# Down-projection weight loads and splits moved earlier in the sweep, with four load semaphores, and the token-number write on the vector engine re-expressed

A Trainium2 kernel in raw Bass, reviewed for correctness before it was run.

## The reference

~~~python
import numpy as np
import jax
import jax.numpy as jnp
def _softmax(x, axis=-1):
    return jax.nn.softmax(x, axis=axis)
def _gelu(x):
    return jax.nn.gelu(x, approximate=True)
def _silu(x):
    return jax.nn.silu(x)
def _sigmoid(x):
    return jax.nn.sigmoid(x)
def _layernorm(x, axis=-1, eps=1e-05):
    m = jnp.mean(x, axis=axis, keepdims=True)
    v = jnp.var(x, axis=axis, keepdims=True)
    return (x - m) / jnp.sqrt(v + eps)
def _scatter_add(tgt, idx, src, axis=0):
    return tgt.at[idx].add(src)
def _segment_sum(src, seg, n):
    return jax.ops.segment_sum(src, seg, n)
kernel_name = 'mk_xattn_ffn_d1_seqx_r4_d671fd'
def setup_inputs(seed: int=0):
    np.random.seed(seed)
    _w = jnp.asarray
    def _rec_inputs():
        import jax
        import jax.numpy as jnp
        _rk = jax.random.key(seed)
        x = -0.000125 + 0.9999 * jax.random.normal(jax.random.fold_in(_rk, 1), (64, 128, 512), jnp.float32)
        _lenS = 128 - jax.random.randint(jax.random.fold_in(_rk, 7), (64,), 0, max(1, 128 // 4) + 1, jnp.int32)
        _lenS2 = 128 - jax.random.randint(jax.random.fold_in(_rk, 8), (64,), 0, max(1, 128 // 4) + 1, jnp.int32)
        _ctx_2048P = jax.random.normal(jax.random.fold_in(_rk, 11), (64, 16, 512), jnp.float32)
        _ctx_2048c = jax.random.dirichlet(jax.random.fold_in(_rk, 511), 0.3 * jnp.ones((16,), jnp.float32), (64, 128))
        _ctx_2048t = jnp.einsum('bsk,bkd->bsd', _ctx_2048c, _ctx_2048P)
        _ctx_2048t = _ctx_2048t * jax.lax.rsqrt(jnp.mean(jnp.square(_ctx_2048t)) + 1e-12) * 0.953939
        ctx_2048 = -0.000514642 + 1.00011 * (_ctx_2048t + 0.3 * jax.random.normal(jax.random.fold_in(_rk, 611), (64, 128, 512), jnp.float32))
        _validS = jnp.arange(128)[None, :] < _lenS[:, None]
        _validS2 = jnp.arange(128)[None, :] < _lenS2[:, None]
        _causal = jnp.tril(jnp.ones((128, 128), dtype=bool))
        mask_BxS2_bk0 = jnp.logical_not(jnp.broadcast_to(_validS2[:, :], (64, 128)))
        return (x, ctx_2048, mask_BxS2_bk0)
    x, ctx_2048, mask_BxS2_bk0 = _rec_inputs()
    def _L0_xattn_setup():
        import jax, jax.numpy as jnp
        import numpy as np
        key = jax.random.key(seed)
        k1, k2, k3 = jax.random.split(key, 3)
        B, S, D, M = (8, 512, 512, 128)
        hidden_states = jax.random.normal(k1, (B, S, D), dtype=jnp.float32)
        memory_tokens = jax.random.normal(k2, (B, M, D), dtype=jnp.float32)
        memory_mask = jax.random.randint(k3, (B, M), 0, 2).astype(jnp.bool_)
        return {'hidden_states': hidden_states, 'memory_tokens': memory_tokens, 'memory_mask': memory_mask}
    _L0_xattn_all = _L0_xattn_setup()
    _L0_xattn_in = {k: v for k, v in _L0_xattn_all.items() if k in ()}
    del _L0_xattn_all
    def _L0_ffn_setup():
        import jax, jax.numpy as jnp
        import numpy as np
        B, S, H = (4, 512, 512)
        E = 8
        F = H // E
        TOPK = 2
        LORA_R = 16
        LORA_SCALE = 1.0
        key = jax.random.key(seed)
        ks = jax.random.split(key, 7)
        x = jax.random.normal(ks[0], (B, S, H), dtype=jnp.float32)
        G = jax.random.normal(ks[1], (H, E), dtype=jnp.float32)
        gate_w = jax.random.normal(ks[2], (E, F, H), dtype=jnp.float32) * np.float32(np.sqrt(2.0 / H))
        up_w = jax.random.normal(ks[3], (E, F, H), dtype=jnp.float32) * np.float32(np.sqrt(2.0 / H))
        down_w = jax.random.normal(ks[4], (E, H, F), dtype=jnp.float32) * np.float32(np.sqrt(2.0 / F))
        lora_A = jax.random.normal(ks[5], (E, LORA_R, H), dtype=jnp.float32) * np.float32(np.sqrt(2.0 / H))
        lora_B = jax.random.normal(ks[6], (E, H, LORA_R), dtype=jnp.float32) * np.float32(np.sqrt(2.0 / LORA_R))
        return {'x': x, 'G': G, 'gate_w': gate_w, 'up_w': up_w, 'down_w': down_w, 'lora_A': lora_A, 'lora_B': lora_B}
    _L0_ffn_all = _L0_ffn_setup()
    _L0_ffn_in = {k: v for k, v in _L0_ffn_all.items() if k in ('G', 'gate_w', 'up_w', 'down_w', 'lora_A', 'lora_B')}
    del _L0_ffn_all
    return {'x': x, 'ctx_2048': ctx_2048, 'mask_BxS2_bk0': mask_BxS2_bk0, 'L0_ffn_G': _L0_ffn_in['G'], 'L0_ffn_gate_w': _L0_ffn_in['gate_w'], 'L0_ffn_up_w': _L0_ffn_in['up_w'], 'L0_ffn_down_w': _L0_ffn_in['down_w'], 'L0_ffn_lora_A': _L0_ffn_in['lora_A'], 'L0_ffn_lora_B': _L0_ffn_in['lora_B']}
def reference(x, ctx_2048, mask_BxS2_bk0, L0_ffn_G, L0_ffn_gate_w, L0_ffn_up_w, L0_ffn_down_w, L0_ffn_lora_A, L0_ffn_lora_B):
    import jax
    import jax.numpy as jnp
    def _L0_xattn_ref(hidden_states, memory_tokens, memory_mask):
        import jax, jax.numpy as jnp
        import numpy as np
        B, S, D = hidden_states.shape
        scale = 1.0 / jnp.sqrt(jnp.asarray(D, hidden_states.dtype))
        scores = jnp.einsum('bsd,bmd->bsm', hidden_states, memory_tokens) * scale
        neg_inf = jnp.asarray(-1e+30, scores.dtype)
        scores = jnp.where(memory_mask[:, None, :], scores, neg_inf)
        attn = jax.nn.softmax(scores, axis=-1)
        readout = jnp.einsum('bsm,bmd->bsd', attn, memory_tokens)
        valid_b = jnp.any(memory_mask, axis=-1)
        out = jnp.where(valid_b[:, None, None], readout, jnp.zeros_like(readout))
        return out
    def _L0_ffn_ref(x, G, gate_w, up_w, down_w, lora_A, lora_B):
        import jax, jax.numpy as jnp
        import numpy as np
        B, S, H = (4, 512, 512)
        E = 8
        F = H // E
        TOPK = 2
        LORA_R = 16
        LORA_SCALE = 1.0
        scores = jax.nn.softmax(jnp.einsum('bsh,he->bse', x, G), axis=-1)
        value, indices = jax.lax.top_k(scores, TOPK)
        onehot = jax.nn.one_hot(indices, E, dtype=value.dtype)
        w = jnp.einsum('bsk,bske->bse', value, onehot)
        gate = jax.nn.silu(jnp.einsum('bsh,efh->bsef', x, gate_w))
        up = jnp.einsum('bsh,efh->bsef', x, up_w)
        gated = gate * up
        out = jnp.einsum('bsef,bse,ehf->bsh', gated, w, down_w)
        lr = jnp.einsum('bsh,erh->bser', x, lora_A)
        out = out + LORA_SCALE * jnp.einsum('bser,bse,ehr->bsh', lr, w, lora_B)
        return out
    x = x + _L0_xattn_ref(_layernorm(x, axis=-1), ctx_2048, mask_BxS2_bk0)
    x = x + _L0_ffn_ref(_layernorm(x, axis=-1), L0_ffn_G, L0_ffn_gate_w, L0_ffn_up_w, L0_ffn_down_w, L0_ffn_lora_A, L0_ffn_lora_B)
    return x
_drawn_inputs = setup_inputs
def setup_inputs(seed=0):
    import zlib
    import numpy as np
    out = dict(_drawn_inputs(seed))
    spreads = {}
    factors = {}
    for name, (base, spread) in spreads.items():
        noise = np.random.default_rng([zlib.crc32(name.encode()), seed]).standard_normal(out[name].shape)
        drawn = base * np.exp(spread * noise) if base else spread * noise
        out[name] = jnp.asarray(drawn.astype(out[name].dtype))
    for name, factor in factors.items():
        out[name] = (out[name] * factor).astype(out[name].dtype)
    return out
~~~

## The kernel before

This version passed the check below.

Parts that the change does not touch are left out, as marked.

~~~python
from contextlib import ExitStack
import numpy as np
import concourse.bass as bass
from concourse import mybir
F32 = mybir.dt.float32
F32R = mybir.dt.float32r
BF16 = mybir.dt.bfloat16
I32 = mybir.dt.int32
U32 = mybir.dt.uint32
U8 = mybir.dt.uint8
ALU = mybir.AluOpType
ACT = mybir.ActivationFunctionType
AX = mybir.AxisListType
B, S, D = 64, 128, 512
P = 128
KD = D // P
E, FE, R = 8, 64, 16
TOK = B * S
EPS = 1e-5
BIG = 1e30
SCALE = 1.0 / np.sqrt(float(D))
TB = 4
NB = B // TB
EP = E - 1
REGION = TOK + 2 * P
PADS = [REGION * e + P for e in range(EP)]
FIRST = [at + P for at in PADS]
NOWHERE = EP * REGION
ROWS = NOWHERE + P
XW, SHIFT, RSTD, W1, ROW1, W2, ROW2, TOKEN = 520, 512, 513, 514, 515, 516, 517, 518
ZW = D + XW
NQ = TOK // P + EP - 1
GU = 2 * FE + R
WE = KD * GU
Q = FE // 2
KG = 3 * Q
assert 2 * R == Q
BA = 11
KA = TB * BA - (EP - 1)
COVER = TB * BA + 2 * EP
KEPT = 64
GB, EB = 4, 3
assert E <= 1 << EB
GROUPS = [range(at, min(at + GB, hi)) for lo, hi in ((0, KA), (KA, NQ)) for at in range(lo, hi, GB)]
EARLY_GROUPS = -(-KA // GB)
assert COVER <= NQ
GP = 32
SEG = 3 * E
SWEEP = B + 2
WARM = 44, 12
SUMS_AT = sorted([*range(TB * 2 + 3, B, TB), TB * 5 + 1, TB * 9 + 1])
assert len(SUMS_AT) == 2 * E
ADDED_AT = [t + 1 if t % TB == TB - 1 else t for t in SUMS_AT]
TICKS = 2 * NQ + 3
TALLY, EARLY_TABLE = TB * BA + 4, TB * BA + 10
RANKED, SHARED, PACE, TABLE, SKIP = 1, 5, 3, 27, 34
RX, RC, RE = 11, 6, 16
assert RC % 2 == 0
CG, CT = D, D + E
CW = CT + KD * (S + E)
RO, RS = 9, 12
RI = RO + RS
IDENT, BEFORE, BASE, ROW0, LAST0, IOTA, NEXT, PART, SIGN, LOW, IDS, STRIPS, PACK = np.cumsum(
    [0, P, P, 2 * E, 2 * E, 2 * E, E, SEG, 1, 1, 1, TB, 2 * E]).tolist()
NCONST = PACK + len(GROUPS)
def xattn_moe(nc, x, cc, mask, wg, dn, g, consts, out):
    with ExitStack() as stack:
        def sb_of(held, name, shape, dt=F32):
            return held.enter_context(nc.sbuf_tensor(name, [P] + shape, dt))
        def sb(name, shape, dt=F32):
            return sb_of(stack, name, shape, dt)
        def sem(name):
            return stack.enter_context(nc.semaphore(name))
        def bank(name):
            return stack.enter_context(nc.psum_tensor(name, [P, 512], F32))
        bank0, bank1, bank2, bank3 = (bank(f"bank{i}") for i in range(4))
        rd_ps = [stack.enter_context(nc.psum_tensor(f"rd{i}", [P, 1024], F32)) for i in range(2)]
        RD, RG = 256, 768
        xT_ps, sc_ps, pT_ps, rt_ps = bank0, bank1, bank2, bank3
        GMEAN, TABLES, OVER, PROD, STRIP = 128, (64, 256), 448, 0, 128
        hT_ps, gu_ps = (bank0, bank1), (bank2, rd_ps[0][:, 512:1024])
# ... lines 82 to 99 left out
        Z = 16
# ... lines 101 to 105 left out
        bounds, over = sb("bounds", [2, SEG + 1]), sb("over", [2])
        lanes, skip = sb("lanes", [2, COVER - KA], BF16), sb("skip", [2, COVER - KA], I32)
        expert, table, first_row = sb("expert", [2]), sb("table", [4]), sb("first_row", [2, NQ], I32)
        packed = sb("packed", [2, len(GROUPS)], I32)
        with ExitStack() as sweep:
            dn_hi = sb_of(sweep, "dn_hi", [2, D])
            x_sb = sb_of(sweep, "x_sb", [RX, D + E])
            cc_sb = sb_of(sweep, "cc_sb", [RC, CW])
            mask_sb, any_sb = sb_of(sweep, "mask_sb", [S], U8), sb_of(sweep, "any_sb", [1])
            bias, valid = sb_of(sweep, "bias", [S + E], BF16), sb_of(sweep, "valid", [B])
            st1, mv, var = sb_of(sweep, "st1", [2, 6]), sb_of(sweep, "mv", [2, TB, 2]), sb_of(sweep, "var", [2, TB])
            stats = sb_of(sweep, "stats", [2, 2, TB, 6])
            apart, means, sums = (sb_of(sweep, name, [2, TB]) for name in ("apart", "means", "sums"))
            neg, norm = sb_of(sweep, "neg", [2, TB]), sb_of(sweep, "norm", [2, 1, TB, 2])
            std1 = sb_of(sweep, "std1", [2, TB])
            xn, xnT = sb_of(sweep, "xn", [2, D]), sb_of(sweep, "xnT", [2, KD, P])
            masked, rowmin = sb_of(sweep, "masked", [2, S]), sb_of(sweep, "rowmin", [2, 1])
            prob, rowsum, rinv = sb_of(sweep, "prob", [2, S]), sb_of(sweep, "rowsum", [2, 1]), sb_of(sweep, "rinv", [2, 1])
            pT = sb_of(sweep, "pT", [2, S])
            xe = sb_of(sweep, "xe", [RE, XW])
            top, which = sb_of(sweep, "top", [2, TB, E]), sb_of(sweep, "which", [2, TB, E], U32)
            lexp, lsum, linv = sb_of(sweep, "lexp", [TB, E + 2]), sb_of(sweep, "lsum", [TB]), sb_of(sweep, "linv", [TB])
            pair, turned = sb_of(sweep, "pair", [TB, 2]), sb_of(sweep, "turned", [TB])
            hot = sb_of(sweep, "hot", [2, TB, 2 * E], BF16)
            place = sb_of(sweep, "place", [TB, 2, E])
        z_shared = sb("z_shared", [RS, ZW])
        def rows_of(q):
            slot = q % RI
            return z_own[:, slot, :] if slot < RO else z_shared[:, slot - RO, :]
        x1_rows = nc.dram_tensor("x1_rows", (ROWS, XW), F32).ap()
        z_rows = nc.dram_tensor("z_rows", (ROWS, ZW), F32).ap()
        x_loaded = [sem(f"x_loaded{i}") for i in range(RX)]
        cc_loaded = [sem(f"cc_loaded{i}") for i in range(RC)]
        const_loaded, g_loaded, wg_loaded, dn_loaded, dn_hi_ready, dn_low_left, dn_ready = map(
            sem, ("const_loaded", "g_loaded", "wg_loaded", "dn_loaded", "dn_hi_ready", "dn_low_left", "dn_ready"))
        mask_loaded = sem("mask_loaded")
        rested, set_up, ones_set, pad_set, before_ready = sem("rested"), sem("set_up"), sem("ones_set"), sem("pad_set"), sem("before_ready")
        st1_done, mv1_ready, early_step, norm_step, xn_ready = map(sem, ("st1_done", "mv1_ready", "early_step", "norm_step", "xn_ready"))
        x_stats, x1_stats, moment, x_scale_ready, x_norm_ready = map(sem, ("x_stats", "x1_stats", "moment", "x_scale_ready", "x_norm_ready"))
        xT_done, xnT_ready, scores_done = map(sem, ("xT_done", "xnT_ready", "scores_done"))
        any_ready, valid_done, valid_ready, bias_ready = map(sem, ("any_ready", "valid_done", "valid_ready", "bias_ready"))
        masked_ready, prob_ready, rinv_ready = map(sem, ("masked_ready", "prob_ready", "rinv_ready"))
        pT_done, pT_ready, readout_done, x1_ready = map(sem, ("pT_done", "pT_ready", "readout_done", "x1_ready"))
        avg_set, mean_done, mean_ready, g_centred = map(sem, ("avg_set", "mean_done", "mean_ready", "g_centred"))
        strips_done, strips_ready, prod_done, prod_ready, part_ready = map(
            sem, ("strips_done", "strips_ready", "prod_done", "prod_ready", "part_ready"))
        after_set = sem("after_set")
        top_ready, which_ready, pair_ready, gap_step, turn_step, lexp_ready, hot_ready = map(
            sem, ("top_ready", "which_ready", "pair_ready", "gap_step", "turn_step", "lexp_ready", "hot_ready"))
        lsum_ready, linv_ready, count_done, place_ready, row_ready, token_ready, weight_ready = map(
            sem, ("lsum_ready", "linv_ready", "count_done", "place_ready", "row_ready", "token_ready", "weight_ready"))
        x1_scattered = [sem(f"x1_scattered{i}") for i in range(RE // TB)]
        total_done, tab_set, tab_step, table_ready, tabT_done, tabT_ready = map(
            sem, ("total_done", "tab_set", "tab_step", "table_ready", "tabT_done", "tabT_ready"))
        lanes_done, skip_ready = sem("lanes_done"), sem("skip_ready")
        padded = [sem(f"padded{k}") for k in range(2)]
        row_loaded = [sem(f"row_loaded{i}") for i in range(RI)]
        row_left = [sem(f"row_left{i}") for i in range(RI)]
        h_ready, hT_done, hT_ready, gu_done, th_ready, t1_ready, gg_ready, ggT_done, hi_ready, lo_ready, again, y_done, z_ready = map(
            sem, ("h_ready", "hT_done", "hT_ready", "gu_done", "th_ready", "t1_ready", "gg_ready", "ggT_done", "hi_ready", "lo_ready",
                  "again", "y_done", "z_ready"))
        MOMENTS = 6
        def dn_part(i):
            return (dn_a, dn_b)[i % 2][:, i // 2, 0:D]
        def left(q, ring):
# ... lines 171 to 188 left out
        def _(sp):
            def load_x(n):
                if n >= RX:
                    sp.wait_ge(x1_ready, n - RX + 1)
                sp.dma_start(x_sb[:, n % RX, 0:D], x[n]).then_inc(x_loaded[n % RX], 16)
            def load_cc(n):
                if n >= RC:
                    sp.wait_ge(readout_done, n - RC + 1)
                sp.dma_start(cc_sb[:, n % RC, :], cc[n]).then_inc(cc_loaded[n % RC], 16)
            load_x(0)
            load_x(1)
            load_x(2)
            load_cc(0)
            load_x(3)
            load_x(4)
            load_cc(1)
            load_x(5)
            load_cc(2)
            load_x(6)
            load_cc(3)
            load_x(7)
            load_x(8)
            load_cc(4)
            load_x(9)
            load_x(10)
            load_cc(5)
            for n in range(5, B):
                if n + 1 < B:
                    load_cc(n + 1)
                if n + 6 < B:
                    load_x(n + 6)
                if n % 6 == 1 and (n - 7) // 6 in range(E):
                    e = (n - 7) // 6
                    sp.dma_start(wg_sb[:, e, :], wg[:, e, :]).then_inc(wg_loaded, 16)
                if n % 6 == 4 and (n - 10) // 6 in range(E):
                    at = (PADS + [NOWHERE])[(n - 10) // 6]
                    if n == 10:
                        sp.wait_ge(pad_set, 2)
                    sp.dma_start(x1_rows[at:at + P, :], pad[:, D:ZW]).then_inc(padded[0], 16)
                if n + 6 in SUMS_AT:
                    i = SUMS_AT.index(n + 6)
                    sp.dma_start(dn_part(i).bitcast(F32), dn[:, i % 2, i // 2, :]).then_inc(dn_loaded, 16)
            def load_block(q):
                k, at = divmod(q, NQ)
                first = sp.value_load(first_row[KEPT:KEPT + 1, k, at:at + 1], min_val=0, max_val=ROWS - P)
                if q >= RI:
                    sp.wait_ge(row_left[q % RI], left(q, RI))
                if k == 0:
                    sp.dma_start(rows_of(q)[:, D:ZW], x1_rows[bass.ds(first, P), :]).then_inc(row_loaded[q % RI], 16)
                else:
                    sp.dma_start(rows_of(q), z_rows[bass.ds(first, P), :]).then_inc(row_loaded[q % RI], 16)
            def scattered(batches):
                for i in range(RE // TB):
                    sp.wait_ge(x1_scattered[i], all_left(batches, i, RE // TB) * TB)
            def blocks_left(n):
                for i in range(RI):
                    sp.wait_ge(row_left[i], all_left(n, i, RI))
            sp.wait_ge(tabT_ready, 1)
            sp.wait_ge(padded[0], 16 * E)
            scattered(BA)
            for q in range(2 * NQ):
                if q == RO:
                    for row in PADS + [NOWHERE]:
                        sp.dma_start(z_rows[row:row + P, :], pad[:]).then_inc(padded[1], 16)
                    sp.wait_ge(x1_ready, B)
                    sp.wait_ge(dn_ready, 2 * E)
                if q == KA:
                    sp.wait_ge(tabT_ready, 2)
                    scattered(NB)
                if q == NQ:
                    blocks_left(COVER)
                    sp.wait_ge(padded[1], 16 * E)
                if q == NQ + KA:
                    blocks_left(NQ)
# ... lines 263 to 265 left out
        def _(pe):
# ... lines 267 to 303 left out
            def context_by_g(i):
                pe.wait_ge(strips_ready, i + 1)
                pe.matmul(rd_ps[0][:, PROD:PROD + 2 * E], g_parts[:], const_sb[:, STRIPS:STRIPS + 2 * E], start=True, stop=True).then_inc(prod_done, 1)
            def mean_g():
                pe.wait_ge(avg_set, 1)
                pe.wait_ge(g_loaded, 16)
                for k in range(KD):
                    mm = pe.matmul(pT_ps[:, GMEAN:GMEAN + E], avg, g_sb[:, k, :], start=(k == 0), stop=(k == KD - 1))
# ... lines 312 to 363 left out
            warm_up(WARM[0])
            pe.wait_ge(const_loaded, 16)
            pe.wait_ge(any_ready, 1)
            pe.matmul(rt_ps[:, 0:B], any_sb[0:B, :].broadcast_to([B, P]), ident[0:B, 0:B], start=True, stop=True).then_inc(valid_done, 1)
# ... lines 368 to 423 left out
            def down(q, at):
# ... lines 425 to 430 left out
                pe.matmul(y_ps[j][:], ggT_b[:, j, :], b_flat[:, bass.ds(at, D)], start=False, stop=True).then_inc(y_done, 1)
            pe.wait_ge(wg_loaded, 16 * E)
            pe.wait_ge(dn_ready, 2 * E)
            experts = {0: expert_at(0)}
            for t in range(TICKS):
# ... lines 436 to 463 left out
        def _(act):
# ... lines 465 to 467 left out
                    act.wait_ge(scores_done, n - 1)
                act.copy(xnT[:, n % 2, :, :], xT_ps[:].rearrange("p (k s) -> p k s", k=KD)).then_inc(xnT_ready, 1)
            def keep_pT(n):
                act.wait_ge(pT_done, n + 1)
                if n >= 2:
                    act.wait_ge(readout_done, n - 1)
                act.activation(pT[:, n % 2, :], pT_ps[:, 0:S], ACT.Copy, scale=valid[:, n:n + 1]).then_inc(pT_ready, 1)
            def keep_strips(i):
                act.wait_ge(strips_done, i + 1)
                if i >= 1:
                    act.wait_ge(prod_done, i)
                act.copy(g_parts[:], rd_ps[0][:, STRIP:STRIP + S]).then_inc(strips_ready, 1)
            def keep_prod(i):
                slot = 2 * i % RC
                act.wait_ge(prod_done, i + 1)
                act.copy(cc_sb[:, slot:slot + 2, CG:CT], rd_ps[0][:, PROD:PROD + 2 * E].rearrange("p (n e) -> p n e", n=2)).then_inc(prod_ready, 1)
            def normalise_x(n):
                m, b = divmod(n, TB)
                if m < 2:
                    act.wait_ge(early_step, 5 * early_group(n) + 5)
                else:
                    act.wait_ge(x_norm_ready, 2 * (m - 1))
                if n >= 2:
                    act.wait_ge(xT_done, n - 1)
                act.activation(xn[:, n % 2, :], x_sb[:, n % RX, 0:D], ACT.Identity, scale=norm[:, m % 2, 0, b, 1:2],
                               bias=norm[:, m % 2, 0, b, 0:1]).then_inc(xn_ready, 1)
            def down_hi(i):
                act.wait_ge(dn_loaded, 16 * (i + 1))
                if i >= 2:
                    act.wait_ge(dn_ready, i - 1)
                act.activation(dn_hi[:, i % 2, :].bitcast(F32R), dn_part(i).bitcast(F32), ACT.Copy, scale=const_sb[:, SIGN:SIGN + 1]).then_inc(dn_hi_ready, 1)
            def down_left(i):
                act.wait_ge(dn_hi_ready, i + 1)
                act.activation(dn_part(i).bitcast(F32), dn_part(i).bitcast(F32), ACT.Copy, scale=const_sb[:, LOW:LOW + 1]).then_inc(dn_low_left, 1)
            def softmax_exp(n):
                act.wait_ge(masked_ready, n + 1)
                if n >= 2:
                    act.wait_ge(pT_done, n - 1)
                    act.wait_ge(rinv_ready, n - 1)
                act.activation(prob[:, n % 2, :], masked[:, n % 2, :], ACT.Exp, scale=-1.0, bias=rowmin[:, n % 2, :],
                               accum_out=rowsum[:, n % 2, :]).then_inc(prob_ready, 1)
            def router_exp(m):
                act.wait_ge(gap_step, 2 * m + 2)
                act.wait_ge(turn_step, 2 * m + 2)
                act.activation(lexp[:], lexp[:], ACT.Exp).then_inc(lexp_ready, 1)
            act.dma_start(mask_sb[0:B, :], mask).then_inc(mask_loaded, 16)
            act.dma_start(const_sb[:], consts).then_inc(const_loaded, 16)
            act.dma_start(g_sb[:], g).then_inc(g_loaded, 16)
            act.wait_ge(const_loaded, 16)
            act.copy(tile_of[:], ident[:, 0:B]).then_inc(before_ready, 1)
            act.copy(before[:], const_sb[:, BEFORE:BEFORE + P]).then_inc(before_ready, 1)
            act.copy(base[:], const_sb[:, BASE:BASE + 2 * E]).then_inc(before_ready, 1)
            normalise_x(0)
            act.wait_ge(valid_done, 1)
            act.copy(valid[:], rt_ps[:, 0:B]).then_inc(valid_ready, 1)
# ... lines 523 to 577 left out
        def _(dve):
# ... lines 579 to 594 left out
            def moment_sums(j):
# ... lines 596 to 604 left out
                dve.tensor_tensor(apart[:, kinds(j), :], of[:, :, :, 1], of[:, :, :, 4], ALU.subtract).then_inc(moment, 1)
                dve.tensor_tensor(means[:, kinds(j), :], of[:, :, :, 1], of[:, :, :, 4], ALU.add).then_inc(moment, 1)
                dve.tensor_tensor(sums[:, kinds(j), :], of[:, :, :, 2], of[:, :, :, 5], ALU.add).then_inc(moment, 1)
            def moment_square(j):
                dve.wait_ge(moment, MOMENTS * (j - 1) + 1)
                dve.scalar_tensor_tensor(out=apart[:, kinds(j), :], in0=apart[:, kinds(j), :], scalar=D / 4.0, in1=apart[:, kinds(j), :],
                                         op0=ALU.mult, op1=ALU.mult).then_inc(moment, 1)
            def moment_add(j):
                dve.wait_ge(moment, MOMENTS * (j - 1) + 4)
                dve.tensor_tensor(sums[:, kinds(j), :], sums[:, kinds(j), :], apart[:, kinds(j), :], ALU.add).then_inc(moment, 1)
            def moment_var(j):
                dve.wait_ge(moment, MOMENTS * (j - 1) + 5)
                dve.tensor_scalar(var[:, kinds(j), :], sums[:, kinds(j), :], 1.0 / D, EPS, ALU.mult, ALU.add).then_inc(moment, 1)
            def x_norm(m):
                dve.wait_ge(x_scale_ready, m - 1)
# ... lines 620 to 624 left out
            def mask_rows():
                dve.wait_ge(mask_loaded, 16)
                dve.tensor_reduce(any_sb[0:B, :], mask_sb[0:B, :], AX.X, ALU.max).then_inc(any_ready, 1)
                dve.memset(bias[:], 0.0).then_inc(bias_ready, 1)
                dve.wait_ge(any_ready, 1)
# ... lines 630 to 645 left out
            def add_readout(n):
# ... lines 647 to 653 left out
                dve.scalar_tensor_tensor(out=xe[:, n % RE, 0:D + E], in0=rd_ps[n % 2][:, RD:RG + E], scalar=rinv[:, n % 2, :], in1=x_sb[:, n % RX, :],
                                         op0=ALU.mult, op1=ALU.add).then_inc(x1_ready, 1)
            def stats_x1(n):
                m, b = divmod(n, TB)
                dve.wait_ge(x1_ready, n + 1)
                if m >= 2 and b == 0:
                    dve.wait_ge(moment, MOMENTS * (m - 1))
                dve.bn_stats(stats[:, (m + 1) % 2, 1, b, :], xe[:, n % RE, 0:D]).then_inc(x1_stats, 1)
            def slots_of(m):
                at = TB * m % RE
                return slice(at, at + TB)
            def best(n):
                m, b = divmod(n, TB)
                dve.wait_ge(x1_ready, n + 1)
                if m >= 2 and b == 0:
                    dve.wait_ge(gap_step, 2 * (m - 1))
                dve.max(top[:, m % 2, b, :], xe[:, n % RE, D:D + E]).then_inc(top_ready, 1)
            def which_best(n):
                m, b = divmod(n, TB)
                dve.wait_ge(top_ready, n + 1)
                if m >= 2 and b == 0:
                    dve.wait_ge(pair_ready, m - 1)
                dve.max_index(which[:, m % 2, b, :], top[:, m % 2, b, :], xe[:, n % RE, D:D + E]).then_inc(which_ready, 1)
            def choose_pair(m):
                first, second = which[:, m % 2, :, 0], which[:, m % 2, :, 1]
# ... lines 679 to 685 left out
            def choose_hot(m):
# ... lines 687 to 689 left out
                dve.tensor_tensor(hot[:, m % 2, :, :].rearrange("p b (k e) -> p b k e", k=2),
                                  pair[:].rearrange("p b (k o) -> p b k o", o=1).broadcast_to([P, TB, 2, E]),
                                  const_sb[:, IOTA:IOTA + E].rearrange("p (b k e) -> p b k e", b=1, k=1).broadcast_to([P, TB, 2, E]),
                                  ALU.is_equal).then_inc(hot_ready, 1)
            def locate_place(m):
                counted = rt_ps[:, 0:TB * 2 * E]
                dve.wait_ge(count_done, m + 1)
                dve.wait_ge(hot_ready, m + 1)
                if m >= 1:
                    dve.wait_ge(row_ready, m)
                dve.tensor_tensor(place[:].rearrange("p b k e -> p (b k e)"), counted, hot[:, m % 2, :, :].rearrange("p b f -> p (b f)"),
                                  ALU.mult).then_inc(place_ready, 1)
            def locate_row(m):
                dve.wait_ge(place_ready, m + 1)
                with nc.allow_low_precision(reason="one row number and zeros, exact in float32"):
                    dve.tensor_reduce(xe[:, slots_of(m), ROW1:ROW2 + 1:2].bitcast(I32), place[:], AX.X, ALU.add).then_inc(row_ready, 1)
            def weigh_sum(m):
                dve.wait_ge(lexp_ready, m + 1)
                dve.tensor_reduce(lsum[:], lexp[:, :, 0:E], AX.X, ALU.add).then_inc(lsum_ready, 1)
            def weigh_inverse(m):
                dve.wait_ge(lsum_ready, m + 1)
                dve.reciprocal(linv[:], lsum[:]).then_inc(linv_ready, 1)
            def weigh_row(m):
                own = slots_of(m)
                dve.wait_ge(linv_ready, m + 1)
                dve.scalar_tensor_tensor(out=xe[:, own, W1:W2 + 1:2], in0=lexp[:, :, E:E + 2], scalar=0.5,
                                         in1=linv[:].rearrange("p (b o) -> p b o", o=1).broadcast_to([P, TB, 2]),
                                         op0=ALU.mult, op1=ALU.mult).then_inc(weight_ready, 1)
            def number(m):
                dve.tensor_scalar(xe[:, slots_of(m), TOKEN].bitcast(I32), const_sb[:, IDS:IDS + TB], float(TB * P * m), None, ALU.add).then_inc(token_ready, 1)
            def centre_g():
                dve.wait_ge(mean_done, 1)
                dve.tensor_copy(g_mean[:], pT_ps[:, GMEAN:GMEAN + E]).then_inc(mean_ready, 1)
                dve.wait_ge(mean_ready, 1)
                dve.tensor_tensor(g_strip[:, :, 0:E], g_sb[:], g_mean[:].rearrange("p (k e) -> p k e", k=1).broadcast_to([P, KD, E]), ALU.subtract).then_inc(g_centred, 1)
            EARLY, LATE = 4, 26
            q_here = const_sb[:, PART:PART + 1]
            def per_pass(at, n):
                return const_sb[:, at:at + 2 * n].rearrange("p (k e) -> p k e", k=2)
            def tally():
                return rt_ps[:, 0:2 * E].rearrange("p (k e) -> p k e", k=2)
            def early_counts():
                dve.wait_ge(tab_set, 5)
                dve.wait_ge(total_done, 1)
                dve.tensor_tensor(counts[:], tally(), per_pass(ROW0, E), ALU.subtract).then_inc(tab_step, 1)
            def early_filled():
                dve.wait_ge(tab_step, 1)
                dve.tensor_scalar(filled[:], counts[:], 7, None, ALU.logical_shift_right).then_inc(tab_step, 1)
            def early_scan():
                dve.wait_ge(tab_step, 2)
                dve.tensor_scalar(scan[0][:, :, Z:Z + E], filled[:], 1.0, None, ALU.mult).then_inc(tab_step, 1)
                dve.tensor_scalar(filled128[:], filled[:], -float(P), None, ALU.mult).then_inc(tab_step, 1)
            def late_counts():
                dve.wait_ge(total_done, 2)
                dve.tensor_tensor(total127[:], tally(), per_pass(LAST0, E), ALU.subtract).then_inc(tab_step, 1)
                dve.wait_ge(tab_step, 17)
                dve.tensor_tensor(left_i[:], total127[:], filled128[:], ALU.add).then_inc(tab_step, 1)
                dve.wait_ge(tab_step, 18)
                dve.tensor_scalar(n_blocks[:], left_i[:], 7, None, ALU.logical_shift_right).then_inc(tab_step, 1)
                dve.wait_ge(tab_step, 19)
                dve.tensor_scalar(n_left[:], n_blocks[:], 1.0, None, ALU.mult).then_inc(tab_step, 1)
            def late_blocks():
# ... lines 752 to 754 left out
                dve.tensor_scalar(two, n_left[:], 2.0, None, ALU.min).then_inc(tab_step, 1)
                dve.scalar_tensor_tensor(out=starts[:, :, E:2 * E], in0=n_left[:], scalar=-float(P), in1=total127[:], op0=ALU.mult, op1=ALU.add).then_inc(tab_step, 1)
                dve.wait_ge(tab_step, 23)
                dve.tensor_tensor(others, n_left[:], two, ALU.subtract).then_inc(tab_step, 1)
                dve.tensor_tensor(starts[:, :, E:2 * E], starts[:, :, E:2 * E], per_pass(LAST0, E), ALU.add).then_inc(tab_step, 1)
                dve.wait_ge(tab_step, 25)
                dve.scalar_tensor_tensor(out=starts[:, :, 2 * E:SEG], in0=two, scalar=float(P), in1=starts[:, :, E:2 * E], op0=ALU.mult, op1=ALU.add).then_inc(tab_step, 1)
            def sum_step(done, i, n):
                have, to, step = scan[i % 2], scan[1 - i % 2], 1 << i
                dve.wait_ge(tab_step, done + i)
                dve.tensor_tensor(to[:, :, Z:Z + n], have[:, :, Z:Z + n], have[:, :, Z - step:Z - step + n], ALU.add).then_inc(tab_step, 1)
            def sum_up(done, steps, n):
                for i in range(steps):
                    sum_step(done, i, n)
            def place_blocks(done, n):
                dve.wait_ge(tab_step, done)
                dve.tensor_scalar(past[:, :, 0:n], scan[1][:, :, Z:Z + n], q_here, None, ALU.is_le).then_inc(tab_step, 1)
                dve.tensor_scalar(row_at[:, :, 0:n + 1], scan[1][:, :, Z - 1:Z + n], q_here, -float(P), ALU.subtract, ALU.mult).then_inc(tab_step, 1)
            def place_starts(done, n):
                dve.wait_ge(tab_step, done + 2)
                dve.tensor_tensor(row_at[:, :, 0:n + 1], row_at[:, :, 0:n + 1], starts[:, :, 0:n + 1], ALU.add).then_inc(tab_step, 1)
            def jump_blocks(done, n):
                dve.wait_ge(tab_step, done)
                dve.tensor_tensor(jump[:, :, 0:n], row_at[:, :, 1:n + 1], row_at[:, :, 0:n], ALU.subtract).then_inc(tab_step, 1)
                dve.tensor_tensor(picked[:, :, 0:n], past[:, :, 0:n],
                                  const_sb[:, NEXT:NEXT + n].rearrange("p (k e) -> p k e", k=1).broadcast_to([P, 2, n]), ALU.mult).then_inc(tab_step, 1)
            def jump_past(done, n):
                dve.wait_ge(tab_step, done + 2)
                dve.tensor_tensor(jump[:, :, 0:n], jump[:, :, 0:n], past[:, :, 0:n], ALU.mult).then_inc(tab_step, 1)
                dve.tensor_reduce(expert[:], picked[:, :, 0:n], AX.X, ALU.add).then_inc(tab_step, 1)
            def jump_sums(done, n):
                dve.wait_ge(tab_step, done + 4)
                dve.tensor_reduce(jumps[:], jump[:, :, 0:n], AX.X, ALU.add).then_inc(tab_step, 1)
            def set_table(done):
                dve.wait_ge(tab_step, done)
                dve.tensor_tensor(jumps[:], jumps[:], row_at[:, :, 0], ALU.add).then_inc(tab_step, 1)
                dve.tensor_scalar(table[:, 0:2], expert[:], 1.0, None, ALU.mult).then_inc(table_ready, 1)
            def set_rows(done):
                dve.wait_ge(tab_step, done + 1)
                dve.tensor_scalar(table[:, 2:4], jumps[:], float(NOWHERE), None, ALU.min).then_inc(table_ready, 1)
            def overlap():
                for i in (1, 2):
# ... lines 797 to 801 left out
                dve.wait_ge(tab_step, 44)
                dve.tensor_reduce(over[:], jump[:], AX.X, ALU.add).then_inc(tab_step, 1)
            def overlap_lanes():
                dve.wait_ge(tab_step, 45)
                dve.wait_ge(table_ready, 4)
                dve.tensor_tensor(over[:], over[:], table[:, 2:4], ALU.subtract).then_inc(tab_step, 1)
                dve.wait_ge(tab_step, 46)
                dve.tensor_scalar(over[:], over[:], 0.0, float(P), ALU.max, ALU.min).then_inc(tab_step, 1)
                dve.wait_ge(tab_step, 47)
                for k in range(2):
# ... lines 812 to 826 left out
            dve.memset(scan[1][:], 0.0).then_inc(tab_set, 1)
            dve.memset(starts[:], float(NOWHERE)).then_inc(tab_set, 1)
            dve.memset(bounds[:], 0.0).then_inc(tab_set, 1)
            early_stats(0)
# ... lines 831 to 837 left out
            for t in range(SWEEP):
# ... lines 839 to 913 left out
                if t == 1:
                    dve.wait_ge(tab_set, 4)
                    dve.wait_ge(const_loaded, 16)
                    dve.tensor_copy(starts[:, :, 0:E], per_pass(ROW0, E)).then_inc(tab_set, 1)
                if in_sweep(t, 2):
# ... lines 919 to 937 left out
            def gated(q):
# ... lines 939 to 942 left out
                dve.scalar_tensor_tensor(out=halves(t1[:, j, :])[:, 0:3:2, :], in0=halves(th[:, j, :]), scalar=1.0, in1=halves(gu_ps[j][:, 0:FE]),
                                         op0=ALU.add, op1=ALU.mult).then_inc(t1_ready, 1)
                dve.wait_ge(t1_ready, q + 1)
                if q >= 2:
# ... lines 947 to 957 left out
            def add_expert(q):
# ... lines 959 to 965 left out
                dve.scalar_tensor_tensor(out=row[:, D:2 * D], in0=y_ps[q % 2][:], scalar=row[:, weight:weight + 1], in1=row[:, D:2 * D],
                                         op0=ALU.mult, op1=ALU.add).then_inc(z_ready, 1)
            dve.memset(t1[:, :, Q:2 * Q], 2.0)
            for t in range(TICKS):
# ... lines 970 to 1010 left out
        def _(pool):
            def early_norms(i):
# ... lines 1013 to 1015 left out
                if i >= 1:
                    pool.wait_ge(early_step, done)
                pool.tensor_scalar(var[:, 0, b], mv[:, m, b, 1], EPS, None, ALU.add).then_inc(early_step, 1)
                pool.tensor_scalar(neg[:, 0, b], mv[:, m, b, 0], -1.0, None, ALU.mult).then_inc(early_step, 1)
                pool.wait_ge(early_step, done + 2)
# ... lines 1021 to 1028 left out
            def norms(m):
# ... lines 1030 to 1034 left out
                pool.tensor_scalar(neg[:, 1, :], means[:, 1, :], -0.5, None, ALU.mult).then_inc(norm_step, 1)
                pool.tensor_tensor(xe[:, own, RSTD], var[:, 1, :], nhalf[:, 1, :], ALU.pow).then_inc(norm_step, 1)
                pool.wait_ge(norm_step, 3 * m + 2)
                pool.tensor_tensor(xe[:, own, SHIFT], neg[:, 1, :], xe[:, own, RSTD], ALU.mult).then_inc(norm_step, 1)
            def gaps(m):
                mine = top[:, m % 2, :, :]
# ... lines 1041 to 1045 left out
                pool.wait_ge(gap_step, 2 * m + 1)
                pool.tensor_tensor(lexp[:, :, 0:E], lexp[:, :, 0:E], xe[:, own, RSTD:RSTD + 1].broadcast_to([P, TB, E]), ALU.mult).then_inc(gap_step, 1)
            def rows_at(row, at):
                return bass.IndirectOffsetOnAxis(ap=row[:, at:at + 1].bitcast(I32), axis=0)
# ... lines 1050 to 1055 left out
            def scatter_x1(n):
                m, row = n // TB, xe[:, n % RE, :]
                pool.wait_ge(row_ready, m + 1)
                pool.wait_ge(norm_step, 3 * m + 3)
                pool.wait_ge(token_ready, m + 1)
                pool.wait_ge(weight_ready, m + 1)
                pool.indirect_dma_start(out=x1_rows[:, :], out_offset=rows_at(row, ROW1), in_=row, in_offset=None,
# ... lines 1063 to 1067 left out
            def down_parts(i):
                pool.wait_ge(dn_low_left, i + 1)
                pool.tensor_tensor(dn_part(i), dn_part(i).bitcast(F32), dn_hi[:, i % 2, :], ALU.add).then_inc(dn_ready, 1)
            def scatter_block(q):
                row = rows_of(q)
# ... lines 1073 to 1087 left out
            pool.wait_ge(pad_set, 1)
            pool.wait_ge(const_loaded, 16)
            pool.tensor_scalar(after[:], const_sb[:, BEFORE:BEFORE + P], -1.0, 1.0, ALU.mult, ALU.add).then_inc(after_set, 1)
            pool.tensor_scalar(pad[:, D + ROW2:D + TOKEN + 1].bitcast(I32), const_sb[:, PART:PART + 1].broadcast_to([P, 2]), float(ROWS), None, ALU.add).then_inc(pad_set, 1)
            for t in range(SWEEP):
                if in_sweep(t, 10):
# ... lines 1094 to 1121 left out
def kernel(x, ctx_2048, mask_BxS2_bk0, L0_ffn_G, L0_ffn_gate_w, L0_ffn_up_w, L0_ffn_down_w, L0_ffn_lora_A, L0_ffn_lora_B):
# ... lines 1123 to 1143 left out
    consts[:, NEXT:NEXT + SEG] = np.tile(np.append(np.ones(E - 1), 1 - E), 3)
# ... lines 1145 to 1157 left out
    args = [nc.dram_tensor(n, a.shape, mybir.dt.from_np(a.dtype), kind="ExternalInput").ap() for n, a in arrays.items()]
    args.append(nc.dram_tensor("out_x", (TOK, D), F32, kind="ExternalOutput").ap())
# ... lines 1160 to 1162 left out
~~~

## The change

The change moves the preparation of the first nine of the sixteen down-projection parts forward, so that the first is split at tick 7 instead of tick 11 and the extra mid-sweep ticks 21 and 37 are no longer needed. A separate list, `WEIGHTS_AT`, fixes the sync-queue step of each load, and the early loads then follow one another closely. Four rotating semaphores give each load in flight its own completion count. The token numbers are now produced by a three-operand vector instruction with a zero tensor, which has no two-port mode, in place of `tensor_scalar`.

~~~diff
--- before.py
+++ after.py
@@ -47,11 +47,12 @@
 GP = 32
 SEG = 3 * E
 SWEEP = B + 2
 WARM = 44, 12
-SUMS_AT = sorted([*range(TB * 2 + 3, B, TB), TB * 5 + 1, TB * 9 + 1])
+SUMS_AT = [TB + 3, TB * 2 + 1, *range(TB * 2 + 3, B, TB)]
 assert len(SUMS_AT) == 2 * E
 ADDED_AT = [t + 1 if t % TB == TB - 1 else t for t in SUMS_AT]
+WEIGHTS_AT = [max(t - 6, TB + 1 + i) for i, t in enumerate(SUMS_AT)]
 TICKS = 2 * NQ + 3
 TALLY, EARLY_TABLE = TB * BA + 4, TB * BA + 10
 RANKED, SHARED, PACE, TABLE, SKIP = 1, 5, 3, 27, 34
 RX, RC, RE = 11, 6, 16
@@ -135,11 +136,11 @@
         x1_rows = nc.dram_tensor("x1_rows", (ROWS, XW), F32).ap()
         z_rows = nc.dram_tensor("z_rows", (ROWS, ZW), F32).ap()
         x_loaded = [sem(f"x_loaded{i}") for i in range(RX)]
         cc_loaded = [sem(f"cc_loaded{i}") for i in range(RC)]
-        const_loaded, g_loaded, wg_loaded, dn_loaded, dn_hi_ready, dn_low_left, dn_ready = map(
-            sem, ("const_loaded", "g_loaded", "wg_loaded", "dn_loaded", "dn_hi_ready", "dn_low_left", "dn_ready"))
-        mask_loaded = sem("mask_loaded")
+        const_loaded, g_loaded, wg_loaded, dn_hi_ready, dn_low_left, dn_ready = map(
+            sem, ("const_loaded", "g_loaded", "wg_loaded", "dn_hi_ready", "dn_low_left", "dn_ready"))
+        mask_loaded, dn_loaded = sem("mask_loaded"), [sem(f"dn_loaded{i}") for i in range(4)]
         rested, set_up, ones_set, pad_set, before_ready = sem("rested"), sem("set_up"), sem("ones_set"), sem("pad_set"), sem("before_ready")
         st1_done, mv1_ready, early_step, norm_step, xn_ready = map(sem, ("st1_done", "mv1_ready", "early_step", "norm_step", "xn_ready"))
         x_stats, x1_stats, moment, x_scale_ready, x_norm_ready = map(sem, ("x_stats", "x1_stats", "moment", "x_scale_ready", "x_norm_ready"))
         xT_done, xnT_ready, scores_done = map(sem, ("xT_done", "xnT_ready", "scores_done"))
@@ -224,11 +225,11 @@
                     at = (PADS + [NOWHERE])[(n - 10) // 6]
                     if n == 10:
                         sp.wait_ge(pad_set, 2)
                     sp.dma_start(x1_rows[at:at + P, :], pad[:, D:ZW]).then_inc(padded[0], 16)
-                if n + 6 in SUMS_AT:
-                    i = SUMS_AT.index(n + 6)
-                    sp.dma_start(dn_part(i).bitcast(F32), dn[:, i % 2, i // 2, :]).then_inc(dn_loaded, 16)
+                if n in WEIGHTS_AT:
+                    i = WEIGHTS_AT.index(n)
+                    sp.dma_start(dn_part(i).bitcast(F32), dn[:, i % 2, i // 2, :]).then_inc(dn_loaded[i % 4], 16)
             def load_block(q):
                 k, at = divmod(q, NQ)
                 first = sp.value_load(first_row[KEPT:KEPT + 1, k, at:at + 1], min_val=0, max_val=ROWS - P)
                 if q >= RI:
@@ -491,9 +492,9 @@
                     act.wait_ge(xT_done, n - 1)
                 act.activation(xn[:, n % 2, :], x_sb[:, n % RX, 0:D], ACT.Identity, scale=norm[:, m % 2, 0, b, 1:2],
                                bias=norm[:, m % 2, 0, b, 0:1]).then_inc(xn_ready, 1)
             def down_hi(i):
-                act.wait_ge(dn_loaded, 16 * (i + 1))
+                act.wait_ge(dn_loaded[i % 4], 16 * (i // 4 + 1))
                 if i >= 2:
                     act.wait_ge(dn_ready, i - 1)
                 act.activation(dn_hi[:, i % 2, :].bitcast(F32R), dn_part(i).bitcast(F32), ACT.Copy, scale=const_sb[:, SIGN:SIGN + 1]).then_inc(dn_hi_ready, 1)
             def down_left(i):
@@ -715,9 +716,10 @@
                 dve.scalar_tensor_tensor(out=xe[:, own, W1:W2 + 1:2], in0=lexp[:, :, E:E + 2], scalar=0.5,
                                          in1=linv[:].rearrange("p (b o) -> p b o", o=1).broadcast_to([P, TB, 2]),
                                          op0=ALU.mult, op1=ALU.mult).then_inc(weight_ready, 1)
             def number(m):
-                dve.tensor_scalar(xe[:, slots_of(m), TOKEN].bitcast(I32), const_sb[:, IDS:IDS + TB], float(TB * P * m), None, ALU.add).then_inc(token_ready, 1)
+                dve.scalar_tensor_tensor(out=xe[:, slots_of(m), TOKEN].bitcast(I32), in0=const_sb[:, IDS:IDS + TB], scalar=float(TB * P * m),
+                                         in1=zeros[:, 0:TB], op0=ALU.add, op1=ALU.add).then_inc(token_ready, 1)
             def centre_g():
                 dve.wait_ge(mean_done, 1)
                 dve.tensor_copy(g_mean[:], pT_ps[:, GMEAN:GMEAN + E]).then_inc(mean_ready, 1)
                 dve.wait_ge(mean_ready, 1)
~~~

## The check

The check is the build for the chip, then a run in the instruction-level simulator with its race detector on. The run must end, and the outputs must be finite and agree with the reference within bounds. The ways it can end:

A. it passes
B. a data race: two accesses to the same memory (SBUF, PSUM or DRAM) that nothing orders, a PSUM bank conflict among them
C. a semaphore race: a wait that different increments can meet, or an increment or clear that is not ordered with a wait and can change what the wait sees
D. deadlock or hang: instructions wait on each other for ever, whether the build finds the cycle, the simulator stops, or the run times out
E. NaN or inf turns up in an output or on the way
F. wrong values: finite, but they differ from the reference by more than the check allows
G. a read of memory that was never written or still holds another tile's data, or an access out of bounds
H. the build refuses the kernel: no space, an operand or instruction that the hardware rules do not allow, or a check of the builder such as low-precision accumulation
I. the chip stops the program with an error

## The review, before the run

**Schedule lists.** `SUMS_AT` becomes 7, 9, then 11, 15, …, 63. That is 2 + 14 = 16 distinct sorted entries, so the assert holds. `ADDED_AT` is 8, 9, 12, 16, …, 64, inside `SWEEP` = 66. `WEIGHTS_AT` is max(1,5)=5, max(3,6)=6, max(5,7)=7, max(9,8)=9, then 13, 17, …, 57. All are distinct and inside SP's `range(5, B)`, so `index` never loses a part and all sixteen loads are issued.

**Load before use, hang.** ACT's wait for part 0 should fall by tick 7, if the hidden loop keys `down_hi` on `SUMS_AT`. The load is issued at SP step 5, after `load_cc(6)` needs `readout_done` 1 and `load_x(11)` needs `x1_ready` 1. Parts 1, 2 and 3 go at steps 6, 7 and 9, behind `x1_ready` 2, 3 and 5, for use at later ticks. SP step n needs only batch n−5 finished, well before those ticks. The `pad_set` wait sits at n=10, after these four loads. No cycle is visible.

**Semaphore `dn_loaded[i % 4]`.** Parts i and i+4 share one, and the wait is `16 * (i // 4 + 1)`. Two loads on one semaphore must not be in flight together ahead of a wait for the first one's count alone.
- Part 4 is issued at n=13 behind `x1_ready` ≥ 9. That needs batch 8's softmax from ACT, which should follow tick 7 in ACT's program, by which part 0 was waited for.
- Part 5 is issued at n=17 behind `x1_ready` ≥ 13, against the wait for part 1.
- For i ≥ 2, part i+4 is issued at step t+10 behind `x1_ready` ≥ t+6, against the wait for part i, where t is part i's entry in `SUMS_AT`.

Each second load follows the first one's wait. The Trainium skill's DMA page asks for one semaphore per in-flight slot, and this gives it. Each semaphore receives 4 × 16 = 64, and the last wait is 64.

**`dn_hi` double buffer.** `down_hi(i)` waits `dn_ready` ≥ i−1. Part 2 needs part 0 added at Pool tick 8, and part 3 needs part 1 added at Pool tick 9. The old sequence 19, 21, 23 had the same spacing and the same phase modulo `TB`, so Pool and ACT meet in a pattern that already ran. `down_left` waits `dn_hi_ready`, and Pool waits `dn_low_left`. All waits on `dn_ready` ≥ 2E still count sixteen increments.

**Destination of the early loads.** `dn_part(i)` is a distinct slice for each i. Part 0 was already loaded at step 5. Parts 1 and 2 move from steps 9 and 13 to 6 and 7. Nothing shown touches `dn_a` or `dn_b` earlier, and they are not among the shown buffers of the `sweep` stack.

**Constants.** ACT waits `const_loaded` before its loop, so `SIGN` and `LOW` are valid at tick 7.

**`number(m)`.** Output, `in0` and `zeros[:, 0:TB]` should all be [128, 4], starting at partition 0. Values stay below 8192, exact in fp32 and in the conversion to int32. There is no accumulator, so a low-precision accumulation refusal is unlikely. Reuse of the `xe` slot is governed as before, since the call does not move.

**Least trusted place.** `zeros` is defined and filled in lines not shown. If it were missing, the build would refuse it. If another engine fills it, DVE needs an order. By the time group 0 is numbered, DVE has consumed PE, ACT and Pool results that follow their set-up work, so a set-up memset is very likely covered transitively. A memset on DVE itself would be covered by the later same-engine waits such as `dve.wait_ge(top_ready, n + 1)`.

**Resources.** Three more semaphores bring the visible total to about 150, below the 256 on the core, of which some are reserved. The `map` unpacks six names from six strings. A hidden use of `dn_loaded` as a single semaphore would break the build, but the only waiter shown, `down_hi`, is updated.

Chances: A 0.86, B 0.04, C 0.03, D 0.03, E 0.005, F 0.01, G 0.005, H 0.02, I 0.00.

Forecast: A

## The result

The version passed the check. It also gave the right result on a Trainium2 chip.

## An earlier try

An earlier version of this change failed with a semaphore race:

~~~text
SemaphoreRace: Activation (I-12159) waits for semaphore $120 dn_loaded >= 16, which can be met by SP (I-73) (incremented it to 16) and also by SP (I-84) (incremented it to 48): on hardware the wait may pass after either.
~~~

From that version to this one:

~~~diff
--- before.py
+++ after.py
@@ -131,21 +131,21 @@
             place = sb_of(sweep, "place", [TB, 2, E])
         z_shared = sb("z_shared", [RS, ZW])
         def rows_of(q):
             slot = q % RI
             return z_own[:, slot, :] if slot < RO else z_shared[:, slot - RO, :]
         x1_rows = nc.dram_tensor("x1_rows", (ROWS, XW), F32).ap()
         z_rows = nc.dram_tensor("z_rows", (ROWS, ZW), F32).ap()
         x_loaded = [sem(f"x_loaded{i}") for i in range(RX)]
         cc_loaded = [sem(f"cc_loaded{i}") for i in range(RC)]
-        const_loaded, g_loaded, wg_loaded, dn_loaded, dn_hi_ready, dn_low_left, dn_ready = map(
-            sem, ("const_loaded", "g_loaded", "wg_loaded", "dn_loaded", "dn_hi_ready", "dn_low_left", "dn_ready"))
-        mask_loaded = sem("mask_loaded")
+        const_loaded, g_loaded, wg_loaded, dn_hi_ready, dn_low_left, dn_ready = map(
+            sem, ("const_loaded", "g_loaded", "wg_loaded", "dn_hi_ready", "dn_low_left", "dn_ready"))
+        mask_loaded, dn_loaded = sem("mask_loaded"), [sem(f"dn_loaded{i}") for i in range(4)]
         rested, set_up, ones_set, pad_set, before_ready = sem("rested"), sem("set_up"), sem("ones_set"), sem("pad_set"), sem("before_ready")
         st1_done, mv1_ready, early_step, norm_step, xn_ready = map(sem, ("st1_done", "mv1_ready", "early_step", "norm_step", "xn_ready"))
         x_stats, x1_stats, moment, x_scale_ready, x_norm_ready = map(sem, ("x_stats", "x1_stats", "moment", "x_scale_ready", "x_norm_ready"))
         xT_done, xnT_ready, scores_done = map(sem, ("xT_done", "xnT_ready", "scores_done"))
         any_ready, valid_done, valid_ready, bias_ready = map(sem, ("any_ready", "valid_done", "valid_ready", "bias_ready"))
         masked_ready, prob_ready, rinv_ready = map(sem, ("masked_ready", "prob_ready", "rinv_ready"))
         pT_done, pT_ready, readout_done, x1_ready = map(sem, ("pT_done", "pT_ready", "readout_done", "x1_ready"))
         avg_set, mean_done, mean_ready, g_centred = map(sem, ("avg_set", "mean_done", "mean_ready", "g_centred"))
         strips_done, strips_ready, prod_done, prod_ready, part_ready = map(
@@ -222,19 +222,19 @@
                     e = (n - 7) // 6
                     sp.dma_start(wg_sb[:, e, :], wg[:, e, :]).then_inc(wg_loaded, 16)
                 if n % 6 == 4 and (n - 10) // 6 in range(E):
                     at = (PADS + [NOWHERE])[(n - 10) // 6]
                     if n == 10:
                         sp.wait_ge(pad_set, 2)
                     sp.dma_start(x1_rows[at:at + P, :], pad[:, D:ZW]).then_inc(padded[0], 16)
                 if n in WEIGHTS_AT:
                     i = WEIGHTS_AT.index(n)
-                    sp.dma_start(dn_part(i).bitcast(F32), dn[:, i % 2, i // 2, :]).then_inc(dn_loaded, 16)
+                    sp.dma_start(dn_part(i).bitcast(F32), dn[:, i % 2, i // 2, :]).then_inc(dn_loaded[i % 4], 16)
             def load_block(q):
                 k, at = divmod(q, NQ)
                 first = sp.value_load(first_row[KEPT:KEPT + 1, k, at:at + 1], min_val=0, max_val=ROWS - P)
                 if q >= RI:
                     sp.wait_ge(row_left[q % RI], left(q, RI))
                 if k == 0:
                     sp.dma_start(rows_of(q)[:, D:ZW], x1_rows[bass.ds(first, P), :]).then_inc(row_loaded[q % RI], 16)
                 else:
                     sp.dma_start(rows_of(q), z_rows[bass.ds(first, P), :]).then_inc(row_loaded[q % RI], 16)
@@ -487,19 +487,19 @@
                 if m < 2:
                     act.wait_ge(early_step, 5 * early_group(n) + 5)
                 else:
                     act.wait_ge(x_norm_ready, 2 * (m - 1))
                 if n >= 2:
                     act.wait_ge(xT_done, n - 1)
                 act.activation(xn[:, n % 2, :], x_sb[:, n % RX, 0:D], ACT.Identity, scale=norm[:, m % 2, 0, b, 1:2],
                                bias=norm[:, m % 2, 0, b, 0:1]).then_inc(xn_ready, 1)
             def down_hi(i):
-                act.wait_ge(dn_loaded, 16 * (i + 1))
+                act.wait_ge(dn_loaded[i % 4], 16 * (i // 4 + 1))
                 if i >= 2:
                     act.wait_ge(dn_ready, i - 1)
                 act.activation(dn_hi[:, i % 2, :].bitcast(F32R), dn_part(i).bitcast(F32), ACT.Copy, scale=const_sb[:, SIGN:SIGN + 1]).then_inc(dn_hi_ready, 1)
             def down_left(i):
                 act.wait_ge(dn_hi_ready, i + 1)
                 act.activation(dn_part(i).bitcast(F32), dn_part(i).bitcast(F32), ACT.Copy, scale=const_sb[:, LOW:LOW + 1]).then_inc(dn_low_left, 1)
             def softmax_exp(n):
                 act.wait_ge(masked_ready, n + 1)
                 if n >= 2:
~~~

## Why

The riskiest place is the semaphore on which ACT waits for the down-projection parts. The earlier try decides this. With one `dn_loaded`, the tool reported a wait for `>= 16` that could be met by an SP increment to 16 and also by one to 48.

A wait for 16 is `down_hi(0)` under the old line `act.wait_ge(dn_loaded, 16 * (i + 1))`. At 16 per load, 48 is the third load in issue order, which is part 2. `WEIGHTS_AT` begins 5, 6, 7, 9, so parts 0, 1 and 2 leave at successive SP steps, and no printed line makes SP wait for part 0 in between. A count of 16 could then be made up of increments from different loads, and would not say that part 0 had landed. The Trainium skill, in "DMA: Bandwidth & Descriptors", describes this for two DMAs in flight on one semaphore and asks for one semaphore per slot in flight.

The passing version rotates over four: `.then_inc(dn_loaded[i % 4], 16)` against `16 * (i // 4 + 1)`. Parts 0 to 3 now have separate counts. Sharing begins with parts 0 and 4.

- Part 4 goes out at SP step 13, after `load_x(19)` has waited for `x1_ready` ≥ 19 − 11 + 1 = 9.
- Part 5 goes out at step 17, after `x1_ready` ≥ 13, against the wait for part 1.
- For i ≥ 2, part i+4 goes out at step t+10, after `x1_ready` ≥ t+6, where t is part i's entry in `SUMS_AT`.

Batch 8's `x1` depends on ACT's own softmax of batch 8. If ACT's loop, which is left out, runs `down_hi(0)` at tick 7 and the softmax of batch 8 at a later tick, that softmax comes later in ACT's program than the wait for part 0. The second load is therefore not issued before the first one's wait has passed. Each semaphore ends at 4 × 16 = 64, which is the last value waited for.

Small changes, not run:
- With three semaphores, part 3 would share with part 0. It leaves at step 9, after `x1_ready` ≥ 5 only, and whether that places it after the wait for part 0 depends on ACT's loop, which is left out.
- Keeping `16 * (i + 1)` with the rotation would make part 1 wait for 32 on its semaphore. Part 5 would have to supply that, at a step that needs `x1_ready` ≥ 13. ACT, standing at tick 9 or earlier if its loop follows `SUMS_AT`, would not let that count be reached, so the sweep would hang.

The other moved pieces keep their guards. `dn_hi` has two slots, and `down_hi` waits for `dn_ready` ≥ i − 1 before using one again. The closest ticks, 7, 9, 11, have the spacing and the phase modulo 4 of the former 19, 21, 23. Each part has its own `dn_part(i)` slice, and all sixteen steps of `WEIGHTS_AT` are distinct and lie in `range(5, B)`.

The new `number(m)` adds a zero tensor to values below 8192, exact in fp32. The diff from the earlier try leaves it alone, so it has no part in the reported race. Its correctness rests on the final pass, since the lines that fill `zeros` are left out.

The evidence does not settle why the version before, with one count and loads at steps 5, 9, 13, was accepted. Its printed lines do not show what orders similar pairs: part 1 left after `x1_ready` ≥ 5, while part 0 was due later. Nor does it settle why the message names the increment to 48 and not the one to 32.

## On a chip

This version gave the right result on a Trainium2 chip, so its behaviour on a chip is answered for the run made. One right run does not cover every arrival order of DMA increments. That the increments of transfers in flight together can mix rests on the skill page on DMA; the order of each shared pair here rests on the code, part of which is left out.

## The review in hindsight

The forecast was right. The step that decided it was the pairing of parts i and i+4 on `dn_loaded[i % 4]`: it gave the SP step of each second load, turned that into an `x1_ready` count, and compared it with the tick of the earlier wait. The earlier try failed at this semaphore, with a single count in place of four.

One flaw is real but small. The bullets said that batch 8's softmax "should follow tick 7", yet the summary dropped the condition: "Each second load follows the first one's wait." The order depends on ACT's loop, which is left out, so the sentence was stronger than the lines allowed.

The review also did not work out how few semaphores would do. Part 3 leaves after `x1_ready` ≥ 5 only, and whether that places it after the wait for part 0 depends on ACT's loop, which is left out.

## What to carry to other kernels

When DMA loads are moved closer together, check whether their completion semaphore still tells them apart: a running count over several transfers in flight does not say which one has landed. With rotating semaphores, take each pair that shares one and find the wait that keeps the second load from being issued before the first one has landed or its wait has passed. Change the wait values together with the rotation, and add up each semaphore's total against its last wait.
